# A change to a kernel

A Trainium2 kernel in raw Bass. Each change is traced through the code before it is run; then its result is given, and at the end why.

## The inputs

From the reference program:

~~~python
kernel_name = 'mk_seq_postln_d1_jaxref_r8_7f47a7'
~~~

The reference program's inputs, by name, type and shape:

~~~text
L0_attn_x_BSE: float32 [4, 1024, 128]
L0_attn_w_q: float32 [128, 16, 64]
L0_attn_w_k: float32 [128, 16, 64]
L0_attn_w_v: float32 [128, 16, 64]
L0_attn_w_o: float32 [128, 16, 64]
L0_ffn_W_exp: float32 [128, 512]
L0_ffn_b_exp: float32 [512]
L0_ffn_up_weights: float32 [9, 256, 2, 2]
L0_ffn_up_bias: float32 [512]
L0_ffn_down_weights: float32 [9, 256, 2, 2]
L0_ffn_W_con: float32 [512, 128]
L0_ffn_b_con: float32 [128]
L0_ffn_down_bias: float32 [128]
~~~

## The kernel

This version passes the check below. Parts that the changes do not touch are left out, as marked.

~~~python
from contextlib import ExitStack
import concourse.bass as bass
from concourse import mybir
from concourse.alu_op_type import AluOpType as ALU
ACT = mybir.ActivationFunctionType
F32 = mybir.dt.float32
F32R = mybir.dt.float32r
AX_X = mybir.AxisListType.X
P = 128
B, S, D = 4, 1024, 128
H, K = 16, 64
PAIRS = H // 2
UNITS = B * PAIRS
TILES = S // P
CH = 512
CHUNKS = S // CH
TPC = CH // P
# ... lines 18 to 25 stand in the diff
NS = len(STEPS)
START = [max(0, kt * P - qc * CH) for qc, kt in STEPS]
DIAG = [kt >= TPC * qc for qc, kt in STEPS]
ND = sum(DIAG)
ADDS = [kt > 0 for _, kt in STEPS]
NA = sum(ADDS)
LAG = 2
PRING = 3
# ... lines 34 to 39 left out
MAXES = [("max", ((h, 0, 0), (h, 1, 0))) for h in range(2)]
MAXES += [("max", ((h, qt, 0),)) for qt in range(2, TPC) for h in range(2)]
CHUNK0_MAXES = len(MAXES)
MAXES += [("max", ((0, TPC, 1), (1, TPC, 1)))]
MAXES += [("max", ((h, qt, part),)) for qt in range(TPC, TILES) for part in range(2) for h in range(2)
# ... lines 45 to 61 stand in the diff
NWORK = 4
NF = sum(map(len, FILL))
PREFETCH = [(f, 1) for f in EARLY] + [(f, 1) for fs in FILL for f in fs if f[0] != "norm" and f not in EARLY]
PREFETCH += [(f, 2) for f in EARLY]
OUT_TILES = (2, 2, 2, 2)
assert sum(OUT_TILES) == TILES and all(TPC % n == 0 for n in OUT_TILES) and len(OUT_TILES) == NWORK and NF % NWORK == 0
PER_BATCH = PAIRS * NF + NWORK
NSC = 2
assert 2 * NS % NSC == 0
class At:
    def __init__(self, c, cb=0, cj=0, b=None, j=None):
        self.c, self.cb, self.cj, self.b, self.j = c, cb, cj, b, j
    def __add__(self, n):
        return At(self.c + n, self.cb, self.cj, self.b, self.j)
    def times(self, n):
        return At(self.c * n, self.cb * n, self.cj * n, self.b, self.j)
    def bank(self):
        assert self.cb % NWORK == 0 and self.cj % NWORK == 0
        return self.c % NWORK
    def uses(self):
        return At(self.c // NWORK, self.cb // NWORK, self.cj // NWORK, self.b, self.j)
    def value(self):
        v = 0
        if self.b is not None and self.cb:
            v = self.b * self.cb
        if self.j is not None and self.cj:
            v = self.j * self.cj + v
# ... lines 89 to 101 stand in the diff
    ctx = ExitStack()
    with ctx:
        def sb(name, shape, dt=F32):
            return ctx.enter_context(nc.sbuf_tensor(name, shape, dt))
        def sem(name):
            return ctx.enter_context(nc.semaphore(name))
        X = sb("X", [P, B * TILES, D])
        XTH = sb("XTH", [P, B * S], F32R)
        XTL = sb("XTL", [P, B * S], F32R)
        WQKV = sb("WQKV", [P, 3, H * K])
        WOT = sb("WOT", [P, PAIRS, D])
        OT = sb("OT", [P, PAIRS, S])
# ... lines 114 to 117 left out
        PR = sb("PR", [P, PRING, 2, CH])
        SUM = sb("SUM", [P, CHUNKS, 2, CH])
        VP = sb("VP", [P, 2, TILES, 2 * K])
        VT = sb("VT", [P, CHUNKS, CH])
        WST = sb("WST", [P, 2, 3, P], F32R)
        CMASK = sb("CMASK", [P, CH])
        IDN = sb("IDN", [P, P])
        ONES = sb("ONES", [P, K])
        R0 = sb("R0", [P, CH])
        R = sb("R", [P, CH])
# ... lines 128 to 130 left out
        MV = sb("MV", [P, B * TILES, 2])
        MVT = sb("MVT", [P, TPC, 2])
        BS = sb("BS", [P, TPC, 6])
        RSTD = sb("RSTD", [P, B * TILES])
        HALF = sb("HALF", [P, B * TILES])
        W1 = sb("W1", [P, HID])
# ... lines 137 to 157 stand in the diff
        O = [ctx.enter_context(nc.psum_tensor(f"O{i}", [P, CH], F32)) for i in range(2)]
# ... lines 159 to 165 stand in the diff
        idn_set = sem("idn_set")
        pool_passed, dve_passed = sem("pool_passed"), sem("dve_passed")
        pool_self, dve_self = sem("pool_self"), sem("dve_self")
        laid_made, laid_copied, xt_hi = sem("laid_made"), sem("laid_copied"), sem("xt_hi")
        half_set, eps_added = sem("half_set"), sem("eps_added")
        brow_made, rstd_made, w2_made, w2_copied = sem("brow_made"), sem("rstd_made"), sem("w2_made"), sem("w2_copied")
        weights_hi, weights_lo = sem("weights_hi"), sem("weights_lo")
        work_ready = sem("work_ready")
        work_free = [sem(f"work_free{i}") for i in range(NWORK)]
        qk_hi = sem("qk_hi")
        dup_landed = [sem("dup_landed0"), sem("dup_landed1")]
        ln_made, recip_made, inverse_made = sem("ln_made"), sem("recip_made"), sem("inverse_made")
        negm_made, nrow_made, m_landed = sem("negm_made"), sem("nrow_made"), sem("m_landed")
        scores_ready, exp_done, mask_done = sem("scores_ready"), sem("exp_done"), sem("mask_done")
        pv_done, add_done, o_free = sem("pv_done"), sem("add_done"), sem("o_free")
        h1_added, stats_made = sem("h1_added"), sem("stats_made")
        aggregated = sem("aggregated")
        x1_made, x1t_made, x1t_copied = sem("x1_made"), sem("x1t_made"), sem("x1t_copied")
        hid_ready, gelu_done, y_ready, h2_made = sem("hid_ready"), sem("gelu_done"), sem("y_ready"), sem("h2_made")
# ... lines 185 to 206 stand in the diff
            return made
        def tokens_of(b, j, par, ahead):
            if j is None:
# ... lines 210 to 220 left out
        def prob(s, n=None):
            qc, kt = STEPS[s]
            n = CH - START[s] if n is None else n
            return SUM[:, qc, :, 0:n] if kt == 0 else PR[:, s % PRING, :, 0:n]
        block = ctx.enter_context(nc.Block())
        @block.sync
        def _(sp):
# ... lines 228 to 243 stand in the diff
                    cols = slice(c * CH, (c + 1) * CH)
                    sp.wait_ge(qk_hi, (f_unit.times(2 * CHUNKS) + (2 * c + 1)).value())
                    for h, src, dst in ((0, A, Bh), (1, Bh, A)):
                        sp.dma_start(QH[dst, par, h, cols].bitcast(F32), QH[src, par, h, cols].bitcast(F32))\
                            .then_inc(dup_landed[c], 16)
                    sp.wait_ge(qk_hi, (f_unit.times(2 * CHUNKS) + (2 * c + 2)).value())
                    for h, half in ((0, A), (1, Bh)):
                        sp.dma_start(KH1[half, par, h, cols].bitcast(F32), KHL[half, par, h, cols].bitcast(F32))\
                            .then_inc(dup_landed[c], 16)
            def rows(par, f_unit):
                sp.wait_ge(nrow_made, (f_unit + 1).value())
                for h in range(2):
                    row = K if h == 0 else 0
# ... lines 257 to 288 stand in the diff
                             X[:, g * TPC:(g + 1) * TPC, :]).then_inc(out_stored, 16)
            sp.wait_ge(out_stored, 16 * B * CHUNKS)
        @block.gpsimd
        def _(pool):
            nc.gpsimd.memset(IDN[:], 0.0).then_inc(pool_self, 1)
            nc.gpsimd.memset(CMASK[:], 0.0).then_inc(pool_self, 1)
            pool.wait_ge(pool_self, 1)
# ... lines 296 to 298 left out
            nc.gpsimd.affine_select(out=CMASK[:, CH - P:], in_=CMASK[:, CH - P:], compare_op=ALU.is_ge, fill=LOWEST,
                                    base=0, pattern=[[-1, P]], channel_multiplier=1).then_inc(consts_set, 1)
# ... lines 301 to 304 left out
            pool.wait_ge(ones_rows_set, 1)
            nc.gpsimd.memset(KH1[0:K, :, 1, :].bitcast(F32), 1.0).then_inc(ones_rows_set, 1)
            pool.wait_ge(ones_rows_set, 2)
# ... lines 308 to 318 stand in the diff
            nc.gpsimd.tensor_tensor(BROW[:, :], BROW[:, :], up_b_row, ALU.add).then_inc(brow_made, 1)
            fill = nc.gpsimd.to_reg(0.0)
            def mask(unit, s):
                if not DIAG[s]:
                    return
                pool.wait_ge(exp_done, (unit.times(2 * NS) + (2 * s + 2 + EXP_CREDIT)).value())
                pool.sem_inc(pool_passed, 1)
# ... lines 326 to 328 left out
            def add(unit, s):
# ... lines 330 to 334 left out
                else:
                    pool.wait_ge(exp_done, (unit.times(2 * NS) + (2 * s + 2 + EXP_CREDIT)).value())
                pool.wait_ge(pv_done, (unit.times(NS) + (FIRST_OF[qc] + 1 + PV_CREDIT)).value())
# ... lines 338 to 356 stand in the diff
                nc.gpsimd.tensor_scalar(rs, MV[:, lo:hi, 1], EPS, None, ALU.add).then_inc(eps_added, 1)
                deviations[0] += 1
                pool.wait_ge(eps_added, deviations[0])
                nc.gpsimd.tensor_tensor(rs, rs, HALF[:, 0:hi - lo], ALU.pow).then_inc(rstd_made, 1)
            pool.wait_ge(pv_done, NS * UNITS + PV_CREDIT)
            for n in range(POOL_STAGES):
# ... lines 363 to 378 stand in the diff
                deviation(g * TPC, (g + 1) * TPC)
        @block.tensor
        def _(pe):
            def lay(n):
                what, g = LAY[n]
                if what == "x":
                    pe.wait_ge(in_x[g >= CHUNKS], 16)
                    tiles = [X[:, g * TPC + i, :] for i in range(TPC)]
                elif what == "wo":
                    pe.wait_ge(in_wo, 16)
                    tiles = [wo_nat[:, (g * TPC + i) * P:(g * TPC + i + 1) * P] for i in range(TPC)]
                else:
                    pe.wait_ge(in_con, 16)
                    tiles = [wcon_nat[:, i, :] for i in range(HT)]
                if n >= 4:
                    pe.wait_ge(laid_copied, n - 3)
                for i, tile in enumerate(tiles):
                    t = nc.tensor.transpose(lay_banks[n % 4][:, i * P:(i + 1) * P], tile, IDN[:])
                t.then_inc(laid_made, 1)
# ... lines 398 to 404 left out
            def evacuated(at):
                pe.wait_ge(work_free[at.bank()], (at.uses() + 1).value())
# ... lines 407 to 442 left out
            def norm(f, w, unit):
# ... lines 444 to 448 left out
            def scores(unit, par, s, between):
                qc, kt = STEPS[s]
                q0, n = qc * CH + START[s], CH - START[s]
                for h in range(2):
                    use = 2 * s + h
                    dst = SC[use % NSC][:, 0:n]
                    pe.wait_ge(exp_done, (unit.times(2 * NS) + (use + 1)).value())
                    nc.tensor.matmul(dst, KHL[:, par, h, kt * P:(kt + 1) * P], QH[:, par, h, q0:q0 + n],
                                     start=True, stop=False)
                    if s == 0 and h == 0:
                        pe.wait_ge(m_landed, ((unit + 1).times(32)).value())
                    nc.tensor.matmul(dst, KH1[:, par, h, kt * P:(kt + 1) * P], QL[:, par, h, q0:q0 + n],
                                     start=False, stop=True).then_inc(scores_ready, 1)
                    if h == 0:
                        between()
            def pv(unit, par, s):
                qc, kt = STEPS[s]
                n = CH - START[s]
                if kt == 0:
                    pe.wait_ge(o_free, (unit.times(CHUNKS) + (qc + 1)).value())
                if DIAG[s]:
                    pe.wait_ge(mask_done, (unit.times(ND) + diags_until(s + 1)).value())
                else:
                    pe.wait_ge(exp_done, (unit.times(2 * NS) + (2 * s + 2 + EXP_CREDIT)).value())
                p = prob(s)
                for h in range(2):
# ... lines 475 to 483 stand in the diff
                    def fill(k):
# ... lines 485 to 495 stand in the diff
                unit = At(PAIRS - 1, PAIRS, 0, b)
                for s in range(NS - LAG, NS):
                    pv(unit, 1, s)
                at = flush_base(b)
                tile = 0
                for n, tiles in enumerate(OUT_TILES):
                    if n == 1:
                        norm(("norm", 1, 0), take_work(at), unit)
                        at = at + 1
                    pe.wait_ge(o_free, At((PAIRS - 1) * CHUNKS + tile // TPC + 1 + O_CREDIT, PAIRS * CHUNKS, 0, b).value())
                    w = take_work(at)
                    for i in range(tiles):
                        tok = (tile + i) * P
                        for pr in range(PAIRS):
                            t = nc.tensor.matmul(w[:, i * P:(i + 1) * P], OT[:, pr, tok:tok + P], WOT[:, pr, :],
                                                 start=pr == 0, stop=pr == PAIRS - 1)
                    t.then_inc(work_ready, 1)
                    tile += tiles
                    at = at + 1
# ... lines 515 to 522 stand in the diff
            for i in range(HT):
                t = nc.tensor.matmul(lay_banks[len(LAY) % 4][:, i:i + 1], BROW[:, i * P:(i + 1) * P], ONES[0:1, 0:1],
                                     start=True, stop=True)
# ... lines 526 to 538 stand in the diff
                    if i == 0 and g >= 2:
                        pe.wait_ge(x1t_copied, g - 1)
                    t = nc.tensor.transpose(O[g % 2][:, i * P:(i + 1) * P], X[:, g * TPC + i, :], IDN[:])
                t.then_inc(x1t_made, 1)
            def up(g):
                pe.wait_ge(x1t_copied, g + 1)
                for t_ in range(HT):
                    if g > 0:
                        pe.wait_ge(gelu_done, (g - 1) * HT + t_ + 1)
                    nc.tensor.matmul(hid_banks[t_], W1[:, t_ * P:(t_ + 1) * P], x1T[g % 2], start=True,
                                     stop=True).then_inc(hid_ready, 1)
            def down(g):
                pe.wait_ge(gelu_done, (g + 1) * HT)
                if g >= 2:
                    pe.wait_ge(h2_made, g - 1)
                for i in range(TPC):
                    for t_ in range(HT):
# ... lines 556 to 564 stand in the diff
                    transpose_x1(g + 2)
                if g == DOWN_LAG:
                    pe.wait_ge(down_done, 3 * STAGES)
                    for i in range(HT):
                        t = nc.tensor.transpose(WORK[1][:, i * P:(i + 1) * P], w2t[:, i * P:(i + 1) * P], IDN[:])
# ... lines 570 to 576 left out
        def _(act):
            def hi(dst, src):
                return nc.scalar.activation(dst, src, ACT.Copy)
            def stage_weights(col):
                w = hi(WST[:, 0, :, :], WQKV[:, :, bass.ds(col, P)])
                w.then_inc(weights_hi, 1)
            nc.scalar.preload_act_table_set("natural_log_exp_and_others")
            def lay(n):
                act.wait_ge(laid_made, n + 1)
                hi(XTH[:, n * CH:(n + 1) * CH], lay_banks[n % 4]).then_inc(xt_hi, 1)
# ... lines 587 to 590 left out
            def evacuate(f, at, unit, nxt):
# ... lines 592 to 610 left out
                elif f[0] == "norm":
                    _, qc, back = f
# ... lines 613 to 617 left out
                    nc.scalar.activation(R0[:, :], R0[:, :], ACT.Exp, scale=-1.0).then_inc(recip_made, 1)
            def exp(unit, s, h):
                qc, kt = STEPS[s]
                n, use = CH - START[s], 2 * s + h
                act.wait_ge(scores_ready, (unit.times(2 * NS) + (use + 1)).value())
                if h == 0 and kt == 0:
                    act.wait_ge(o_free, (unit.times(CHUNKS) + (qc + 1)).value())
                elif h == 0:
                    act.wait_ge(pv_done, (unit.times(NS) + (s + 1 - PRING + PV_CREDIT)).value())
# ... lines 627 to 641 stand in the diff
                    if not mine:
                        exp(unit, s, 1)
# ... lines 644 to 661 stand in the diff
                    if t_ == 0 and g > DOWN_LAG:
                        act.wait_ge(y_ready, g - DOWN_LAG)
                    nc.scalar.activation(G[g % (DOWN_LAG + 1)][:, t_, :], hid_banks[t_], ACT.Gelu,
                                         bias=BIAS1[:, t_:t_ + 1]).then_inc(gelu_done, 1)
        @block.vector
        def _(dve):
            links = [0]
            def link(op):
                links[0] += 1
                op.then_inc(dve_self, 1)
                dve.wait_ge(dve_self, links[0])
# ... lines 673 to 677 left out
            def lay(n):
                what, g = LAY[n]
                bank = lay_banks[n % 4]
                if what == "x":
                    dve.wait_ge(xt_hi, n + 1)
                    op = lo(XTL[:, g * CH:(g + 1) * CH], bank, XTH[:, g * CH:(g + 1) * CH])
                else:
                    dve.wait_ge(laid_made, n + 1)
                    if what == "wo":
                        op = nc.vector.tensor_scalar(WOT[:, g * TPC:(g + 1) * TPC, :],
                                                     bank.rearrange("p (t d) -> p t d", t=TPC), -1.0, None, ALU.mult)
                    else:
                        op = nc.vector.tensor_copy(w2t, bank)
                op.then_inc(laid_copied, 1)
            def compose_up(n):
# ... lines 693 to 703 stand in the diff
            def stage_low(col, staged):
                dve.wait_ge(weights_hi, staged.value())
                lo(WST[:, 1, :, :], WQKV[:, :, bass.ds(col, P)], WST[:, 0, :, :]).then_inc(weights_lo, 1)
            stage_low(0, At(1))
            for cr, n in ((exp_done, EXP_CREDIT), (pv_done, PV_CREDIT), (o_free, O_CREDIT)):
                dve.sem_inc(cr, n)
            def consume(f, at, unit, nxt, pair=None):
                w = WORK[at.bank()]
                free = work_free[at.bank()]
                if f[0] == "proj" and f[1] < 2:
                    _, n, c = f
                    done = {(0, 0): 1, (1, 0): 2, (0, 1): 3, (1, 1): 4}[(n, c)]
# ... lines 716 to 752 left out
                elif f[0] == "norm":
                    _, qc, back = f
                    norms = (unit + -back).times(CHUNKS) + qc
                    dve.wait_ge(recip_made, (norms + 1).value())
                    nc.vector.tensor_tensor(R[:, :], w[:, :], R0[:, :], ALU.mult).then_inc(free, 1)
                    dve.wait_ge(free, (at.uses() + 1).value())
                    nc.vector.scalar_tensor_tensor(R[:, :], R[:, :], 2.0, R0[:, :], ALU.subtract,
                                                   ALU.mult).then_inc(inverse_made, 1)
# ... lines 761 to 801 stand in the diff
                for n, tiles in enumerate(OUT_TILES):
# ... lines 803 to 808 stand in the diff
                    nc.vector.tensor_tensor(xs, w, xs, ALU.add).then_inc(work_free[at.bank()], 1)
                    dve.wait_ge(work_free[at.bank()], (at.uses() + 1).value())
                    dve.sem_inc(dve_passed, 1)
# ... lines 812 to 814 left out
                    dve.wait_ge(h1_added, b * TILES + (first + tiles))
                    dve.sem_inc(dve_passed, 1)
                    for i in range(tiles):
                        nc.vector.bn_aggr(MVT[:, i, :], BS[:, i, :]).then_inc(aggregated, 1)
                    dve.wait_ge(aggregated, b * TILES + (first + tiles))
                    nc.vector.tensor_copy(MV[:, bass.ds(b * TILES + first, tiles), :], MVT[:, 0:tiles, :])\
# ... lines 821 to 830 stand in the diff
                nc.vector.tensor_tensor(xs, WORK[g % 2][:, :].rearrange("p (t d) -> p t d", t=TPC), xs,
                                        ALU.add).then_inc(h2_made, 1)
                dve.wait_ge(h2_made, g + 1)
                for i in range(TPC):
                    nc.vector.bn_stats(BS[:, i, :], X[:, g * TPC + i, :]).then_inc(h1_added, 1)
# ... lines 836 to 872 stand in the diff
                if g >= DOWN_LAG:
                    residual(g - DOWN_LAG)
# ... lines 875 to 895 left out
    for i, (shape, dtype) in enumerate(_OUTS):
# ... lines 897 to 902 left out
~~~

## The check

Each version is built for the chip and then run in the instruction-level simulator with its race detector on. The run must end, and the outputs must be finite and agree with the reference within bounds. A version can fail by a data race, a semaphore race, a deadlock, NaN or inf, wrong values, a read of memory that it has not written, or a refusal by the build. The simulator fills memory that was never written with NaN and refuses most reads of bytes that still belong to an earlier tile.

## Change 1, to the kernel above

~~~diff
--- before.py
+++ after.py
@@ -18,8 +18,10 @@
 HID = 512
 HT = HID // P
 STAGES = 9
+BLOCK_STAGES = 7
+AHEAD = 3
 DOWN_LAG = 2
-POOL_STAGES = 5
+POOL_STAGES = 4
 EPS = 1e-5
 LOWEST = -3.0e38
 STEPS = [(qc, kt) for qc in range(CHUNKS) for kt in range(TPC * (qc + 1))]
@@ -45,17 +47,17 @@
           if (qt, part) != (TPC, 1)]
 FILL = [[] for _ in range(NS)]
 FILL[0] = [("proj", 1, 0), ("proj", 0, 1)]
-FILL[1] = [("proj", 1, 1), ("proj", 2, 1)]
-FILL[2] = [("vt", 0), ("norm", 1, 1), ("vt", 1)] + MAXES[0:2]
-FILL[3] = MAXES[2:6]
-FILL[4] = MAXES[6:9]
-FILL[5] = MAXES[9:12] + [("norm", 0, 0)]
-FILL[6] = MAXES[12:16]
-FILL[7] = MAXES[16:19]
-FILL[8] = MAXES[19:21]
+FILL[1] = [("proj", 1, 1), ("proj", 2, 1), ("norm", 1, 1), ("vt", 0)]
+FILL[2] = [("vt", 1)] + MAXES[0:4]
+FILL[3] = MAXES[4:7]
+FILL[4] = MAXES[7:10]
+FILL[5] = MAXES[10:13] + [("norm", 0, 0)]
+FILL[6] = MAXES[13:17]
+FILL[7] = MAXES[17:18]
+FILL[8] = MAXES[18:21]
 FILL[9] = [("mt",)]
-FILL[10] = [("proj", 0, 0)]
-FILL[11] = [("proj", 2, 0)]
+FILL[10] = [("proj", 2, 0), ("proj", 0, 0)]
+FILL[11] = []
 EARLY = [("proj", 0, 0), ("proj", 2, 0)]
 LAST_PROJ = [f for fs in FILL for f in fs if f[0] == "proj" and f not in EARLY][-1]
 assert sum(f[0] == "max" for fs in FILL for f in fs) == len(MAXES)
@@ -89,13 +91,13 @@
         v = v + self.c
         return v
 def butterfly_op(eng, y, scratch, w, stage, rows, part):
-    s = 2 ** stage
+    s, width = 2 ** stage, y.shape[-1]
     pairs = y.rearrange("p (n i s) -> p n s i", i=2, s=s)
     w = w.rearrange("p (n s o i) -> p n s o i", s=s, o=2, i=2)
-    sides = [scratch[:, i * HID:(i + 1) * HID].rearrange("p (n s o) -> p n s o", s=s, o=2) for i in range(2)]
+    sides = [scratch[:, i * width:(i + 1) * width].rearrange("p (n s o) -> p n s o", s=s, o=2) for i in range(2)]
     if part == 2:
         return eng.tensor_tensor(pairs, sides[0], sides[1], ALU.add)
-    src = pairs[:, :, :, part:part + 1].broadcast_to([y.shape[0], HID // 2 // s, s, 2])
+    src = pairs[:, :, :, part:part + 1].broadcast_to([y.shape[0], width // 2 // s, s, 2])
     wt = w[:, :, :, :, part] if rows else w[:, :, :, part, :]
     return eng.tensor_tensor(sides[part], src, wt, ALU.mult)
 def post_norm_layer(nc, x, w_q, w_k, w_v, w_o, W_exp, b_exp, up_w, up_b, down_w, W_con, b_con, down_b, out):
@@ -137,21 +139,27 @@
         W2 = sb("W2", [P, HT, D])
         BC = sb("BC", [P, D])
         BIAS1 = sb("BIAS1", [P, HT])
-        stage_w = [OT[:, i, :] for i in range(PAIRS)] + [VP[:, 1].rearrange("p t k -> p (t k)")]
+        inner_w = [OT[0:HT, st // 4, st % 4 * 2 * P:(st % 4 + 1) * 2 * P] for st in range(BLOCK_STAGES)]
+        outer_w = [OT[0:1, 2 + i, :] for i in range(STAGES - BLOCK_STAGES)]
+        BLOCKS = R[0:HT, 0:P]
         w_raw = PR[:, :, :, :].rearrange("p a h c -> p (a h c)")
         wo_nat = w_raw[:, 0:1024]
         wcon_nat = w_raw[:, 1024:1536].rearrange("p (t d) -> p t d", t=HT)
         up_b_row = w_raw[0:1, 2048:2048 + HID]
         fly = SUM[:, :, :, :].rearrange("p a h c -> p (a h c)")
-        up_scratch, row_scratch = fly[:, 0:2 * HID], fly[0:1, 2 * HID:4 * HID]
+        block_scratch, row_scratch = fly[0:HT, 0:2 * P], fly[0:1, 0:2 * HID]
         down_row = w_raw[:, 2560:2560 + D]
-        BROW = R[0:1, :]
-        late_w = [WQKV[:, i, :] for i in range(3)] + [VP[:, i].rearrange("p t k -> p (t k)") for i in range(2)]
-        late_w += [PR[:, i].rearrange("p h c -> p (h c)") for i in range(3)] + [WQKV[:, 0, :]]
+        BROW = R0[0:1, :]
+        late = [WQKV[:, i, :] for i in range(3)] + [VT[:, :, :].rearrange("p c n -> p (c n)")]
+        up_w_slot = [late[n % 4] for n in range(STAGES)]
+        up_scratch = VP[:, 0].rearrange("p t k -> p (t k)")
+        down_w_slot = [VP[:, 1].rearrange("p t k -> p (t k)")] + [PR[:, i].rearrange("p h c -> p (h c)") for i in range(PRING)]
+        down_w_slot += late + [up_scratch]
+        assert len(down_w_slot) == STAGES
         down_scratch = SUM[:, 0].rearrange("p h c -> p (h c)")
         w2t = W2[:, :, :].rearrange("p t d -> p (t d)")
         ot_flat = OT[:, :, :].rearrange("p a s -> p (a s)")
-        x1T = [ot_flat[:, i * CH:(i + 1) * CH] for i in range(2)]
+        x1T = [CMASK[:, :], SUM[:, 1, 0, :]]
         G = [ot_flat[:, (2 + HT * i) * CH:(2 + HT * i + HT) * CH].rearrange("p (t c) -> p t c", t=HT)
              for i in range(DOWN_LAG + 1)]
         SC = [ctx.enter_context(nc.psum_tensor(f"SC{i}", [P, CH], F32)) for i in range(NSC)]
@@ -159,7 +167,8 @@
         WORK = [ctx.enter_context(nc.psum_tensor(f"WORK{i}", [P, CH], F32)) for i in range(NWORK)]
         in_x, in_w = [sem("in_x0"), sem("in_x1")], sem("in_w")
         in_exp, in_wo, in_con, in_b, in_bc = sem("in_exp"), sem("in_wo"), sem("in_con"), sem("in_b"), sem("in_bc")
-        stage_in = [sem(f"stage_in{i}") for i in range(STAGES)]
+        in_rows, blocks_done, brow_in = sem("in_rows"), sem("blocks_done"), sem("brow_in")
+        up_in, down_in = [[sem(f"{w}_in{i}") for i in range(STAGES)] for w in ("up", "down")]
         up_done, down_done = sem("up_done"), sem("down_done")
         consts_set = sem("consts_set")
         rows_set, ones_rows_set, bc_made = sem("rows_set"), sem("ones_rows_set"), sem("bc_made")
@@ -185,22 +194,45 @@
         out_made, out_stored = sem("out_made"), sem("out_stored")
         EXP_CREDIT, PV_CREDIT, ADD_CREDIT, O_CREDIT = NSC, PRING, PRING, 2
         LAY = [("x", g) for g in range(B * CHUNKS)] + [("wo", g) for g in range(CHUNKS)] + [("con", 0)]
+        def lays_after(n):
+            return [CHUNKS + (n - 8) // 2] if n >= 8 and n % 2 == 0 and CHUNKS + (n - 8) // 2 < len(LAY) else []
+        assert CHUNKS + (len(PREFETCH) - 9) // 2 >= len(LAY)
         lay_banks = [SC[0][:, :], SC[1][:, :], O[0][:, :], O[1][:, :]]
         hid_banks = [SC[0][:, :], SC[1][:, :], WORK[2][:, :], WORK[3][:, :]]
         x_tiles = x.rearrange("b (t p) d -> p (b t) d", p=P)
         out_tiles = out.rearrange("b (t p) d -> p (b t) d", p=P)
         def unit_at(b, j, par):
             return At(par, PAIRS, 2, b, j)
-        def work_base(b, j, par):
-            first = j is None and par == 0
-            return At(len(PREFETCH) + NF * par - (not first), PER_BATCH, 2 * NF, b, j)
+        FIRST, MIDDLE, PENULTIMATE, LAST = range(4)
+        def sweep(eng, window, flush):
+            with eng.Fori(0, B - 1) as b:
+                window(b, None, 0, FIRST)
+                window(b, None, 1, MIDDLE)
+                with eng.Fori(1, PAIRS // 2) as j:
+                    window(b, j, 0, MIDDLE)
+                    window(b, j, 1, MIDDLE)
+                flush(b)
+            window(B - 1, None, 0, FIRST)
+            window(B - 1, None, 1, MIDDLE)
+            with eng.Fori(1, PAIRS // 2 - 1) as j:
+                window(B - 1, j, 0, MIDDLE)
+                window(B - 1, j, 1, MIDDLE)
+            window(B - 1, PAIRS // 2 - 1, 0, PENULTIMATE)
+            window(B - 1, PAIRS // 2 - 1, 1, LAST)
+            flush(B - 1)
+        def work_base(b, j, par, kind):
+            return At(len(PREFETCH) + NF * par - (kind != FIRST) - (len(EARLY) if kind == LAST else 0),
+                      PER_BATCH, 2 * NF, b, j)
         def flush_base(b):
-            return At(len(PREFETCH) + PAIRS * NF - 1, PER_BATCH, 0, b)
-        def fillers(first):
+            left_out = sum(NF - len(fillers(kind)) for kind in (PENULTIMATE, LAST)) if isinstance(b, int) and b == B - 1 else 0
+            return At(len(PREFETCH) + PAIRS * NF - 1 - left_out, PER_BATCH, 0, b)
+        def fillers(kind):
             n, made = 0, []
             for s, fs in enumerate(FILL):
                 for f in fs:
-                    if first and f == ("norm", 1, 1):
+                    if kind == FIRST and f == ("norm", 1, 1):
+                        continue
+                    if (kind == PENULTIMATE and f in EARLY) or (kind == LAST and f[0] != "norm"):
                         continue
                     made.append((s, f, n, 1 + (f in EARLY)))
                     n += 1
@@ -228,16 +260,19 @@
             sp.dma_start(X[:, 0:TILES, :], x_tiles[:, 0:TILES, :]).then_inc(in_x[0], 16)
             for n, w in enumerate((w_q, w_k, w_v)):
                 sp.dma_start(WQKV[:, n, :], w.rearrange("e h k -> e (h k)")).then_inc(in_w, 16)
-            sp.dma_start(R[0:1, :], b_exp.rearrange("(a n) -> a n", a=1)).then_inc(in_b, 16)
+            sp.dma_start(BLOCKS, b_exp.rearrange("(a n) -> a n", a=HT)).then_inc(in_b, 16)
             sp.dma_start(up_b_row, up_b.rearrange("(a n) -> a n", a=1)).then_inc(in_b, 16)
             sp.dma_start(W1[:, :], W_exp).then_inc(in_exp, 16)
             def stage_weights(w, st, dst, done):
                 src = w[st:st + 1].rearrange("a k i o -> a (k i o)").broadcast_to([P, 2 * HID])
                 sp.dma_start(dst, src).then_inc(done, 16)
-            def bulk(stages):
-                for st in stages:
-                    stage_weights(up_w, st, stage_w[st], stage_in[st])
-            bulk(range(0, 3))
+            for st in range(STAGES):
+                w = up_w[st:st + 1].rearrange("s k i o -> s (k i o)")
+                if st < BLOCK_STAGES:
+                    sp.dma_start(inner_w[st], w.rearrange("s (a n) -> (s a) n", a=HT)).then_inc(in_rows, 16)
+                else:
+                    sp.dma_start(outer_w[st - BLOCK_STAGES], w).then_inc(in_rows, 16)
+            sp.dma_start(X[:, TILES:, :], x_tiles[:, TILES:, :]).then_inc(in_x[1], 16)
             def copies(par, f_unit):
                 A, Bh = slice(0, K), slice(K, P)
                 for c in range(CHUNKS):
@@ -257,32 +292,33 @@
                     dst = QL[row:row + 1, par, h, :].rearrange("a (t c) -> a t c", t=TILES)
                     sp.dma_start(dst.bitcast(F32), NROW[h * TILES:(h + 1) * TILES, :].bitcast(F32)).then_inc(m_landed, 16)
             copies(0, At(0))
-            bulk(range(3, STAGES))
-            sp.dma_start(X[:, TILES:, :], x_tiles[:, TILES:, :]).then_inc(in_x[1], 16)
+            sp.wait_ge(blocks_done, 1)
+            sp.dma_start(BROW, BLOCKS).then_inc(brow_in, 16)
             sp.dma_start(wo_nat, w_o.rearrange("e h k -> e (h k)")).then_inc(in_wo, 16)
             sp.dma_start(wcon_nat, W_con.rearrange("(t p) d -> p t d", p=P)).then_inc(in_con, 16)
             sp.dma_start(BC[:, :], b_con.rearrange("(a n) -> a n", a=1).broadcast_to([P, D])).then_inc(in_bc, 16)
             sp.dma_start(down_row, down_b.rearrange("(a n) -> a n", a=1).broadcast_to([P, D])).then_inc(in_bc, 16)
             rows(0, At(0))
-            with sp.Fori(0, B) as b:
-                for par in range(2):
-                    copies(1 - par, unit_at(b, None, par) + 1)
-                    rows(1 - par, unit_at(b, None, par) + 1)
-                with sp.Fori(1, PAIRS // 2) as j:
-                    for par in range(2):
-                        copies(1 - par, unit_at(b, j, par) + 1)
-                        rows(1 - par, unit_at(b, j, par) + 1)
-            sp.wait_ge(m_landed, 32 * (UNITS + 1))
+            def window(b, j, par, kind):
+                if kind != LAST:
+                    unit = unit_at(b, j, par) + 1
+                    copies(1 - par, unit)
+                    rows(1 - par, unit)
+            sweep(sp, window, lambda b: None)
+            sp.wait_ge(m_landed, 32 * UNITS)
             for c in range(CHUNKS):
-                sp.wait_ge(dup_landed[c], 64 * (UNITS + 1))
-            sp.wait_ge(weights_lo, UNITS + 2)
+                sp.wait_ge(dup_landed[c], 64 * UNITS)
+            sp.wait_ge(weights_lo, UNITS)
             for n in range(STAGES):
-                if n == 3:
-                    sp.wait_ge(pv_done, NS * UNITS + PV_CREDIT)
-                    sp.wait_ge(add_done, NA * UNITS + ADD_CREDIT)
-                if n == STAGES - 1:
-                    sp.wait_ge(down_done, 3)
-                stage_weights(down_w, STAGES - 1 - n, late_w[n], stage_in[n])
+                if n >= 4:
+                    sp.wait_ge(up_done, 3 * (n - 3))
+                stage_weights(up_w, n, up_w_slot[n], up_in[n])
+            sp.wait_ge(pv_done, NS * UNITS + PV_CREDIT)
+            sp.wait_ge(add_done, NA * UNITS + ADD_CREDIT)
+            for n in range(STAGES):
+                if n == 1 + PRING:
+                    sp.wait_ge(up_done, 3 * STAGES)
+                stage_weights(down_w, STAGES - 1 - n, down_w_slot[n], down_in[n])
             for g in range(B * CHUNKS):
                 sp.wait_ge(out_made, (g + 1) * TPC)
                 sp.dma_start(out_tiles[:, g * TPC:(g + 1) * TPC, :],
@@ -308,11 +344,15 @@
             pool.sem_inc(add_done, ADD_CREDIT)
             pool_n = 2
             pool.wait_ge(in_b, 32)
+            pool.wait_ge(in_rows, 16 * STAGES)
             for st in range(STAGES):
-                pool.wait_ge(stage_in[st], 16)
+                y, scratch, w = (BLOCKS, block_scratch, inner_w[st]) if st < BLOCK_STAGES else \
+                    (BROW, row_scratch, outer_w[st - BLOCK_STAGES])
+                if st == BLOCK_STAGES:
+                    pool.sem_inc(blocks_done, 1)
+                    pool.wait_ge(brow_in, 16)
                 for part in range(3):
-                    butterfly_op(nc.gpsimd, BROW[:, :], row_scratch, stage_w[st][0:1], st, True, part)\
-                        .then_inc(pool_self, 1)
+                    butterfly_op(nc.gpsimd, y, scratch, w, st, True, part).then_inc(pool_self, 1)
                     pool_n += 1
                     if part > 0:
                         pool.wait_ge(pool_self, pool_n)
@@ -338,19 +378,14 @@
                 pool.wait_ge(add_done, (unit.times(NA) + (adds_until(s) + ADD_CREDIT)).value())
                 total = SUM[:, qc, :, START[s]:]
                 nc.gpsimd.tensor_tensor(total, total, prob(s), ALU.add).then_inc(add_done, 1)
-            def window(b, j, par, first):
+            def window(b, j, par, kind):
                 unit = unit_at(b, j, par)
                 for s in range(NS):
                     mask(unit, s)
                     if s > 0:
                         add(unit, s - 1)
                 add(unit, NS - 1)
-            with pool.Fori(0, B) as b:
-                for par in range(2):
-                    window(b, None, par, par == 0)
-                with pool.Fori(1, PAIRS // 2) as j:
-                    for par in range(2):
-                        window(b, j, par, False)
+            sweep(pool, window, lambda b: None)
             deviations = [0]
             def deviation(lo, hi):
                 rs = RSTD[:, lo:hi]
@@ -363,16 +398,15 @@
                 if n == 0:
                     pool.wait_ge(half_set, 1)
                     pool.wait_ge(stats_made, (B - 1) * TILES)
-                    deviation(0, (B - 1) * TILES)
-                if n == POOL_STAGES - 1:
-                    pool.wait_ge(stats_made, B * TILES)
-                    deviation((B - 1) * TILES, B * TILES)
-                pool.wait_ge(stage_in[n], 32)
+                    deviation(0, AHEAD * TPC)
+                pool.wait_ge(down_in[n], 16)
                 for part in range(3):
-                    butterfly_op(nc.gpsimd, w2t, down_scratch, late_w[n], STAGES - 1 - n, False, part)\
+                    butterfly_op(nc.gpsimd, w2t, down_scratch, down_w_slot[n], STAGES - 1 - n, False, part)\
                         .then_inc(down_done, 1)
                     if part > 0:
                         pool.wait_ge(down_done, 3 * n + part + 1)
+            pool.wait_ge(stats_made, B * TILES)
+            deviation(AHEAD * TPC, B * TILES)
             for g in range(B * CHUNKS):
                 pool.wait_ge(x1_made, (g + 1) * TPC)
                 pool.wait_ge(stats_made, (B * CHUNKS + g + 1) * TPC)
@@ -475,9 +509,9 @@
                     t = nc.tensor.matmul(O[qc][h * K:(h + 1) * K, START[s]:], VP[:, par, kt, h * K:(h + 1) * K],
                                          p[:, h, :], start=kt == 0, stop=s == LAST_OF[qc])
                 t.then_inc(pv_done, 1)
-            def window(b, j, par, first):
-                unit, base = unit_at(b, j, par), work_base(b, j, par)
-                queue = fillers(first)
+            def window(b, j, par, kind):
+                unit, base = unit_at(b, j, par), work_base(b, j, par, kind)
+                queue = fillers(kind)
                 numbers = {f: base + n for _, f, n, _ in queue}
                 for s in range(NS):
                     mine = [(f, n, ahead) for at, f, n, ahead in queue if at == s]
@@ -485,11 +519,14 @@
                         for f, n, ahead in mine[:k]:
                             filler(f, base + n, unit + (ahead - 1), (par + ahead) % 2, tokens_of(b, j, par, ahead), numbers)
                         del mine[:k]
-                    scores(unit, par, s, lambda: fill(1))
-                    fill(1)
+                    def fill_one():
+                        if mine and mine[0][0][0] != "norm":
+                            fill(1)
+                    scores(unit, par, s, fill_one)
+                    fill_one()
                     if s >= LAG:
                         pv(unit, par, s - LAG)
-                    elif not first:
+                    elif kind != FIRST:
                         pv(unit + -1, 1 - par, NS + s - LAG)
                     fill(len(mine))
             def flush(b):
@@ -515,8 +552,8 @@
             pe.wait_ge(laid_copied, CHUNKS)
             for n, (f, ahead) in enumerate(PREFETCH):
                 filler(f, At(n), At(ahead - 2), ahead - 1, 0, {g: At(m) for m, (g, a) in enumerate(PREFETCH) if a == 1})
-            for n in range(CHUNKS, len(LAY)):
-                lay(n)
+                for job in lays_after(n):
+                    lay(job)
             pe.wait_ge(consts_set, 2)
             pe.wait_ge(brow_made, 1)
             pe.wait_ge(laid_copied, len(LAY) - 3)
@@ -526,13 +563,7 @@
             t.then_inc(laid_made, 1)
             pe.wait_ge(ones_rows_set, 2)
             pe.wait_ge(laid_copied, len(LAY) + 1)
-            with pe.Fori(0, B) as b:
-                for par in range(2):
-                    window(b, None, par, par == 0)
-                with pe.Fori(1, PAIRS // 2) as j:
-                    for par in range(2):
-                        window(b, j, par, False)
-                flush(b)
+            sweep(pe, window, flush)
             def transpose_x1(g):
                 for i in range(TPC):
                     pe.wait_ge(x1_made, g * TPC + i + 1)
@@ -556,9 +587,11 @@
                         t = nc.tensor.matmul(WORK[g % 2][:, i * P:(i + 1) * P], G[g % (DOWN_LAG + 1)][:, t_, i * P:(i + 1) * P],
                                              W2[:, t_, :], start=t_ == 0, stop=t_ == HT - 1)
                 t.then_inc(y_ready, 1)
-            pe.wait_ge(stats_made, B * TILES)
+            pe.wait_ge(o_free, CHUNKS * UNITS + O_CREDIT)
             transpose_x1(0)
             transpose_x1(1)
+            for n in range(1, NWORK + 1):
+                evacuated(flush_base(B - 1) + n)
             for g in range(B * CHUNKS):
                 up(g)
                 if g + 2 < B * CHUNKS:
@@ -627,15 +660,15 @@
                     act.wait_ge(add_done, (unit.times(NA) + (adds_until(s + 1 - PRING) + ADD_CREDIT)).value())
                 nc.scalar.activation(prob(s)[:, h, :], SC[use % NSC][:, 0:n], ACT.Exp,
                                      scale=K ** -0.5).then_inc(exp_done, 1)
-            def window(b, j, par, first):
-                unit, base = unit_at(b, j, par), work_base(b, j, par)
-                queue = fillers(first)
+            def window(b, j, par, kind):
+                unit, base = unit_at(b, j, par), work_base(b, j, par, kind)
+                queue = fillers(kind)
                 for s in range(NS):
                     exp(unit, s, 0)
                     mine = [(f, n, ahead) for at, f, n, ahead in queue if at == s]
                     for i, (f, n, ahead) in enumerate(mine):
                         evacuate(f, base + n, unit, (par + ahead) % 2)
-                        if f == LAST_PROJ:
+                        if f == LAST_PROJ and kind in (FIRST, MIDDLE):
                             stage_weights(pair_col(j, par, 2))
                         if i == 0:
                             exp(unit, s, 1)
@@ -644,18 +677,14 @@
             act.wait_ge(rows_set, 1)
             for n, (f, ahead) in enumerate(PREFETCH):
                 evacuate(f, At(n), At(-1), ahead - 1)
+                for job in lays_after(n):
+                    if LAY[job][0] == "x":
+                        lay(job)
                 if f == LAST_PROJ:
                     stage_weights(P)
-            for n in range(CHUNKS, B * CHUNKS):
-                lay(n)
-            with act.Fori(0, B) as b:
-                for par in range(2):
-                    window(b, None, par, par == 0)
-                with act.Fori(1, PAIRS // 2) as j:
-                    for par in range(2):
-                        window(b, j, par, False)
-                evacuate(("norm", 1, 0), flush_base(b) + 1,
-                         At(PAIRS - 1, PAIRS, 0, b), 0)
+            def flush(b):
+                evacuate(("norm", 1, 0), flush_base(b) + 1, At(PAIRS - 1, PAIRS, 0, b), 0)
+            sweep(act, window, flush)
             for g in range(B * CHUNKS):
                 for t_ in range(HT):
                     act.wait_ge(hid_ready, g * HT + t_ + 1)
@@ -693,11 +722,12 @@
                 st, part = n // 3, n % 3
                 if n == 0:
                     dve.wait_ge(in_exp, 16)
+                    dve.wait_ge(pv_done, NS * (UNITS - 1) + PV_CREDIT)
                 if part == 0:
-                    dve.wait_ge(stage_in[st], 16)
+                    dve.wait_ge(up_in[st], 16)
                 if n > 0 and part != 1:
                     dve.wait_ge(up_done, n)
-                butterfly_op(nc.vector, W1[:, :], up_scratch, stage_w[st], st, True, part).then_inc(up_done, 1)
+                butterfly_op(nc.vector, W1[:, :], up_scratch, up_w_slot[st], st, True, part).then_inc(up_done, 1)
             for n in range(CHUNKS):
                 lay(n)
             dve.wait_ge(in_w, 48)
@@ -761,41 +791,43 @@
                     dve.wait_ge(inverse_made, (norms + 1).value())
                     dst = OT[:, bass.ds(pair, 1), qc * CH:(qc + 1) * CH].rearrange("p a c -> p (a c)")
                     nc.vector.tensor_tensor(dst, O[qc][:, :], R[:, :], ALU.mult).then_inc(o_free, 1)
-            def window(b, j, par, first):
-                unit, base = unit_at(b, j, par), work_base(b, j, par)
+            def window(b, j, par, kind):
+                unit, base = unit_at(b, j, par), work_base(b, j, par, kind)
                 mine = par if j is None else j * 2 + par
-                queue = fillers(first)
+                queue = fillers(kind)
                 for i in reversed(range(len(queue) - 1)):
-                    if queue[i][1][0] == "norm":
+                    if queue[i][1][0] == "norm" and queue[i + 1][1][0] != "norm":
                         queue[i], queue[i + 1] = queue[i + 1], queue[i]
                 for s, f, n, ahead in queue:
                     back = f[2] if f[0] == "norm" else 0
                     consume(f, base + n, unit + (ahead - 1), (par + ahead) % 2, pair=mine - back)
-                    if f == MAXES[0]:
+                    if kind == LAST:
+                        for step in range(0, 12) if back else range(12, 3 * STAGES):
+                            compose_up(step)
+                    if f == MAXES[0] and kind in (FIRST, MIDDLE):
                         stage_low(pair_col(j, par, 2), unit + 3)
             dve.wait_ge(consts_set, 1)
-            composed = 0
             for n, (f, ahead) in enumerate(PREFETCH):
                 consume(f, At(n), At(ahead - 2), ahead - 1)
+                for job in lays_after(n):
+                    lay(job)
                 if f == LAST_PROJ:
                     stage_low(P, At(2))
-                if n >= 4 and composed < 3 * STAGES:
-                    compose_up(composed)
-                    composed += 1
-            for n in range(composed, 3 * STAGES):
-                compose_up(n)
-            for n in range(CHUNKS, len(LAY)):
-                lay(n)
             dve.wait_ge(in_bc, 32)
             nc.vector.tensor_tensor(BC[:, :], BC[:, :], down_row, ALU.add).then_inc(bc_made, 1)
             dve.wait_ge(laid_made, len(LAY) + 1)
             nc.vector.tensor_copy(BIAS1[:, :], lay_banks[len(LAY) % 4][:, 0:HT]).then_inc(laid_copied, 1)
-            with dve.Fori(0, B) as b:
-                for par in range(2):
-                    window(b, None, par, par == 0)
-                with dve.Fori(1, PAIRS // 2) as j:
-                    for par in range(2):
-                        window(b, j, par, False)
+            def normalise(g, done):
+                for t in range(g * TPC, (g + 1) * TPC):
+                    nc.vector.tensor_scalar(X[:, t, :], X[:, t, :], MV[:, t, 0:1], RSTD[:, t:t + 1],
+                                            ALU.subtract, ALU.mult).then_inc(done, 1)
+            def copy_x1t(g):
+                dve.wait_ge(x1t_made, g + 1)
+                nc.vector.tensor_copy(x1T[g % 2], O[g % 2][:, :]).then_inc(x1t_copied, 1)
+                xs = X[:, g * TPC:(g + 1) * TPC, :]
+                bc = BC[:, :].rearrange("p (a d) -> p a d", a=1).broadcast_to([P, TPC, D])
+                link(nc.vector.tensor_tensor(xs, xs, bc, ALU.add))
+            def flush(b):
                 at = flush_base(b)
                 unit = At(PAIRS - 1, PAIRS, 0, b)
                 first = 0
@@ -803,6 +835,10 @@
                     if n == 1:
                         consume(("norm", 1, 0), at, unit, 0, pair=PAIRS - 1)
                         at = at + 1
+                    if n == 2 and isinstance(b, int) and b == B - 1:
+                        dve.wait_ge(rstd_made, 1)
+                        for g in range(AHEAD):
+                            normalise(g, x1_made)
                     dve.wait_ge(work_ready, (at + 1).value())
                     xs = X[:, bass.ds(b * TILES + first, tiles), :]
                     w = WORK[at.bank()][:, 0:tiles * P].rearrange("p (t d) -> p t d", t=tiles)
@@ -821,10 +857,7 @@
                         .then_inc(stats_made, tiles)
                     first += tiles
                     at = at + 1
-            def normalise(g, done):
-                for t in range(g * TPC, (g + 1) * TPC):
-                    nc.vector.tensor_scalar(X[:, t, :], X[:, t, :], MV[:, t, 0:1], RSTD[:, t:t + 1],
-                                            ALU.subtract, ALU.mult).then_inc(done, 1)
+            sweep(dve, window, flush)
             def residual(g):
                 dve.wait_ge(y_ready, g + 1)
                 xs = X[:, g * TPC:(g + 1) * TPC, :]
@@ -836,37 +869,29 @@
                 dve.wait_ge(h1_added, (B * CHUNKS + g + 1) * TPC)
                 for i in range(TPC):
                     nc.vector.bn_aggr(MV[:, g * TPC + i, :], BS[:, i, :]).then_inc(stats_made, 1)
-            def copy_x1t(g):
-                dve.wait_ge(x1t_made, g + 1)
-                nc.vector.tensor_copy(x1T[g % 2], O[g % 2][:, :]).then_inc(x1t_copied, 1)
-                xs = X[:, g * TPC:(g + 1) * TPC, :]
-                bc = BC[:, :].rearrange("p (a d) -> p a d", a=1).broadcast_to([P, TPC, D])
-                link(nc.vector.tensor_tensor(xs, xs, bc, ALU.add))
             def result(g):
                 dve.wait_ge(rstd_made, 2 + g + 1)
                 normalise(g, out_made)
-            dve.wait_ge(rstd_made, 2)
             dve.wait_ge(bc_made, 1)
             def compose_down(stages):
                 for n in stages:
-                    dve.wait_ge(stage_in[n], 32)
+                    dve.wait_ge(down_in[n], 16)
                     for part in range(3):
                         if part != 1:
                             dve.wait_ge(down_done, 3 * n + part)
-                        butterfly_op(nc.vector, w2t, down_scratch, late_w[n], STAGES - 1 - n, False, part)\
+                        butterfly_op(nc.vector, w2t, down_scratch, down_w_slot[n], STAGES - 1 - n, False, part)\
                             .then_inc(down_done, 1)
-            for g in range(3):
-                normalise(g, x1_made)
             for g in range(2):
                 copy_x1t(g)
-            compose_down(range(POOL_STAGES, POOL_STAGES + 3))
+            compose_down(range(POOL_STAGES, POOL_STAGES + 2))
             for g in range(B * CHUNKS):
                 if g + 2 < B * CHUNKS:
                     copy_x1t(g + 2)
-                if g + 3 < B * CHUNKS:
-                    normalise(g + 3, x1_made)
+                if g + AHEAD < B * CHUNKS:
+                    dve.wait_ge(rstd_made, 2)
+                    normalise(g + AHEAD, x1_made)
                 if g == 0:
-                    compose_down(range(POOL_STAGES + 3, STAGES))
+                    compose_down(range(POOL_STAGES + 2, STAGES))
                 if g == DOWN_LAG:
                     dve.wait_ge(w2_made, 1)
                     nc.vector.tensor_copy(w2t, WORK[1][:, :]).then_inc(w2_copied, 1)
~~~

### Trace

1. Hunks, in order.
- Constants: `BLOCK_STAGES`, `AHEAD`, `POOL_STAGES` 5→4.
- `FILL` is reordered: `("norm",1,1)` and `("vt",0)` go to step 1, and the early projections go to step 10.
- `butterfly_op` takes its width from `y`.
- Buffers: `inner_w` and `outer_w` in OT, `BLOCKS` in R, `BROW` in R0, up weights in WQKV/VT, up scratch in VP[:,0], `down_w_slot`, and `x1T` in CMASK and SUM[:,1,0].
- Semaphores: `in_rows`, `blocks_done`, `brow_in`, `up_in`, `down_in`.
- `sweep` peels the last batch, with window kinds, `work_base` and `flush_base`.
- Sync: new bias loads, no copies in LAST, new tail.
- Pool: blocked bias butterfly; deviations split at 12 tiles.
- PE: lays inside the prefetch, `fill_one`, `evacuated` before the tail.
- ACT and DVE: the same peeling; `compose_up` moves into LAST; three groups are normalised inside the last flush.

2. Counts. MAXES holds 2+4+1+14 = 21. The new slices are 4+3+3+3+4+1+3 = 21. NF = 2+4+5+3+3+4+4+1+3+1+2+0 = 32, divisible by 4. PREFETCH is 2+28+2 = 32. PER_BATCH = 8·32+4 = 260: FIRST 31, seven windows 224, flush 5. These agree.

3. Do the work numbers stay consecutive in the last batch? Leaving out the batch term, PENULTIMATE (j=3, par 0) starts at 32−1+192 = 223 and uses 30, ending at 253. LAST starts at 32+32−1−2+192 = 253 and uses 2. `left_out` = 2+30 = 32, so the flush starts at 287−32 = 255. No hole. The flush uses 255 to 259, and `evacuated(flush_base(B - 1) + n)` for n=1..4 covers four distinct banks before `up` or `down` reuses WORK.

4. Weight, copy and row counts. Stages are column 0, then P, then windows 0..29: 32, which meets `sp.wait_ge(weights_lo, UNITS)`. Copies and rows are one initial set plus 31 windows: `dup_landed` reaches 64·32 and `m_landed` 32·32. Both waits can be met exactly.

5. Does `("norm",1,1)` at step 1 come before its data? In MIDDLE `fill_one` issues proj 1,1 and proj 2,1, then refuses the norm. `pv(unit + -1, 1 - par, NS + s - LAG)` gives pv 11 of the old unit, and `fill(len(mine))` then issues the norm and vt 0. vt 0 overwrites VP[1-par] after that last pv in PE order. In LAST `mine` is the norm alone: PE issues both scores, pv, then the norm. ACT holds exp(1,1) behind the norm, but score use 3 needs only exps 0 and 1, and the old unit's final add comes before Pool's new window. No cycle.

6. LAST on DVE. The queue is two norms; the added `queue[i + 1][1][0] != "norm"` keeps their order. Norm 1,1 frees O[1] before steps 0..11, norm 0,0 is consumed before steps 12..26. At s=5 PE's norm needs add 3, which Pool issues at its s=4 without needing exp(5,1). The composition only delays; it does not hold back its own input.

7. Up-weight slots. WQKV is rewritten after the last `weights_lo`. VT's last reader is vt 1 of window 30, ahead of mt on PE; mt leads to `nrow_made` and then the final `m_landed`. For n=4, slot 0 waits for `up_done` 3, stage 0 whole; for n=8, 15, stage 4 whole. The scratch VP[:,0] belongs to unit 30, and `dve.wait_ge(pv_done, NS * (UNITS - 1) + PV_CREDIT)` covers its pv. Sizes: 8·128 = 1024 for the scratch, 2·512 for VT.

8. Down slots: 1+3+4+1 = 9. VP[:,1] and PR wait for all pv and adds. At n=4 `sp.wait_ge(up_done, 3 * STAGES)` precedes reuse of WQKV, VT and VP[:,0]. `down_in` no longer shares a semaphore with the up weights.

9. Blocked bias. A block of 128 values has 64 pairs and 256 weights; stages 0..6 have 2s ≤ 128, so four blocks are independent. Each weight row is 1024 = 4·256. Scratch is 2·128. Pool waits after parts 1 and 2, so `blocks_done` follows the completed last sum. Stages 7 and 8 use R0 after `pool.wait_ge(brow_in, 16)`. The Q7 cores are not ordered by program order, as the Trainium skill's GPSIMD page says; here all rows lie on core 0 and waits stand besides.

10. Is `sp.dma_start(BROW, BLOCKS)` accepted? Its sides are [1,512] and [4,128], 512 elements each, in the same order. The surviving rows copy pairs [1,8,128] with [8,128], so equal shapes are not demanded, but that pair differs only by a unit dimension. The Trainium skill does not say what shape matching the builder needs. This remains a build risk.

11. Startup cycle? `copies(0)` needs four `qk_hi`, available by prefetch item 4. `blocks_done` depends only on loads issued before `copies`. wo and con then arrive for lays 8 to 10, after items 20, 22, 24. The rest of X, `X[:, TILES:, :]`, is now loaded before `copies`, so lay 2 after item 8 can run. The assertion is 2+11 = 13 ≥ 11. Bank 3 for the bias column waits `laid_copied` 8, covering lay 7.

12. OT, R0 and SUM are used by the bias until `brow_made`, which PE awaits before `sweep`; norms and exps follow PE work. Whether the omitted max or proj consumers touch R0 cannot be seen.

13. Could `rstd_made` 1 deadlock inside the last flush? Pool needs all pv, issued before PE's flush, `half_set`, and `stats_made` 24 from three earlier batches. The setter of `half_set` is omitted; if DVE sets it, the old `rstd_made` 2 wait, just after the loops, puts it earlier, and the flush's added wait does not obviously precede it. Deviation 0..12 precedes the first `down_in` wait.

14. Tail. `normalise` in flush makes `x1_made` 12; PE waits `o_free` 66 before transposing into O. SUM[:,1,0] had its last adds and norm before that, and Pool's scratch is the disjoint SUM[:,0]. CMASK's visible uses end long before. x1T[0] is rewritten for g=2 only after transpose 2, issued after `up(0)`; TensorE completes matmuls in order per the skill's TensorE page. G overwrites OT after the output matmuls, through `hid_ready`.

15. `rstd_made` 2 needs Pool's four stages and 32 stats; DVE has supplied the stats and waits for it only before group 3. `compose_down(4,5)` then (6,7,8) is nine in all. Group g waits 3+g, matching two initial deviations. No circular wait appears.

16. The riskiest memory reuse is VP[:,0] as scratch, closed by the `pv_done` wait. The unequal DMA shapes are the main unresolved point, with omitted lines behind it. No certain fault follows from the printed lines, so a pass is forecast.

Verdict before the run: it passes the check (chance of passing: 77 in 100).

### Result

The version passed the check.

## Why change 1 passed

A near version failed with a data race:

~~~text
PsumBankConflict: PSUM bank conflict (core 0): DVE READ(O1) and the earlier PE WRITE(O1) both use PSUM bank 3, partitions 0-31, and nothing orders them: the earlier instruction is PE instruction #4235 and engine DVE is only synchronized with PE instructions through #4232.
Prior Instruction I-4392 :  PE Matmult wait:S[mask_done]>=248 out=[dt.float32@O1_set+384:[[512, 64], [1, 128]]] in=[dt.float32@PR_set+2048:[[3072, 128], [1, 128]], dt.float32@VP_set+896:[[2048, 128], [1, 64]]] start_tensor_calc=False stop_tensor_calc=True tile_size=(128, 64) tile_position=(0, 0) 
[cut]
~~~

From that version to this one:

~~~diff
--- before.py
+++ after.py
@@ -520,6 +520,9 @@
                             filler(f, base + n, unit + (ahead - 1), (par + ahead) % 2, tokens_of(b, j, par, ahead), numbers)
                         del mine[:k]
-                    scores(unit, par, s, lambda: fill(1))
-                    fill(1)
+                    def fill_one():
+                        if mine and mine[0][0][0] != "norm":
+                            fill(1)
+                    scores(unit, par, s, fill_one)
+                    fill_one()
                     if s >= LAG:
                         pv(unit, par, s - LAG)
~~~

The tight place is the LAST window, where `(kind == LAST and f[0] != "norm")` leaves the norm alone in its step. At s=1, `("norm", 1, 1)` belongs to unit 30, whose last pv, s=11, is issued in that same step by `pv(unit + -1, 1 - par, NS + s - LAG)`. DVE reads O[1] after waiting for `inverse_made`, which descends from PE's norm, so it is ordered only after PE work up to that norm. `if mine and mine[0][0][0] != "norm":` holds the norm back until `fill(len(mine))`, after pv.

The near version's `fill(1)` issued the norm between the two score heads, ahead of that pv. The message fits: `mask_done` 248 = 31·8, `O1_set+384` is START of s=11 (7·128−512), and `VP_set+896` is par 0, kt 7, so unit 30. DVE was synchronized through #4232 and the pv is #4235. The DVE read is likely `nc.vector.tensor_tensor(dst, O[qc][:, :], R[:, :], ALU.mult)`.

At s=5, `("norm", 0, 0)` needs pv 3, issued in that step; the same guard covers it (near version there: not run). MIDDLE and PENULTIMATE have two projections at s=1 and three maxes at s=5 ahead of the norm.

The deciding rule, that two engines on one PSUM bank need ordering, comes from the message and the PSUM skill page.

On a chip. No chip run of this version is shown, and a pass in the simulator leaves that open.

The trace in hindsight. The forecast was right. Step 5 found the deciding order, "PE issues both scores, pv, then the norm", but used it only to rule out a cycle, not for DVE's read of O[1]; step 6 did not set pv 3 against the s=5 norm.

False: step 5, "then refuses the norm": in MIDDLE `fill_one` is called twice and takes the two projections, so it never meets the norm. Step 13, "all pv, issued before PE's flush": pv 10 and 11 of unit 31 open the flush.

Step 12's R0 doubt and step 13's `half_set` rest on left-out lines; step 10 was a guess about the builder. The pass settles all three for build and simulator.

To carry over. When a peeled last iteration drops filler jobs, check whether the remaining job now issues before the same-engine accumulation whose result a third engine reads on that job's signal. Trace each step where the remaining job stands alone.
